# A change to a kernel

A Trainium2 kernel in Tile for eight cores. Each change is traced through the code before it is run; then its result is given, and at the end why.

## The inputs

From the reference program:

~~~python
kernel_name = 'mk_sandwich_d1_jaxref_r8_21e0ab'
~~~

The reference program's inputs, by name, type and shape, before any split over the cores:

~~~text
L0_attn_x: bfloat16 [4, 1024, 128]
L0_attn_Wq: bfloat16 [128, 128]
L0_attn_bq: bfloat16 [128]
L0_attn_Wk: bfloat16 [128, 128]
L0_attn_bk: bfloat16 [128]
L0_attn_Wv: bfloat16 [128, 128]
L0_attn_bv: bfloat16 [128]
L0_attn_Wo: bfloat16 [128, 128]
L0_attn_bo: bfloat16 [128]
L0_ffn_Wq: bfloat16 [128, 128]
L0_ffn_bq: bfloat16 [128]
L0_ffn_Wk: bfloat16 [128, 128]
L0_ffn_bk: bfloat16 [128]
L0_ffn_Wv: bfloat16 [128, 128]
L0_ffn_bv: bfloat16 [128]
L0_ffn_Wo: bfloat16 [128, 128]
L0_ffn_bo: bfloat16 [128]
L0_ffn_ln1_g: bfloat16 [128]
L0_ffn_ln1_b: bfloat16 [128]
L0_ffn_ln2_g: bfloat16 [128]
L0_ffn_ln2_b: bfloat16 [128]
L0_ffn_gate_w: bfloat16 [128, 8]
L0_ffn_gate_b: bfloat16 [8]
L0_ffn_W1: bfloat16 [8, 128, 512]
L0_ffn_b1: bfloat16 [8, 512]
L0_ffn_W2: bfloat16 [8, 512, 128]
L0_ffn_b2: bfloat16 [8, 128]
~~~

## The kernel

This version passes the check below. Parts that the changes do not touch are left out, as marked.

~~~python
import contextlib
import math
import ml_dtypes
import numpy as np
import concourse.bass as bass
from concourse import mybir
F32 = mybir.dt.float32
BF16 = mybir.dt.bfloat16
ALU = mybir.AluOpType
ACTF = mybir.ActivationFunctionType
ET = mybir.EngineType
I32 = mybir.dt.int32
GROUPS = [list(range(8))]
NB = 2
T = 1024
NQ = 256
KT = 8
H = 16
# ... lines 19 to 21 left out
NEG = -1.0e30
# ... lines 23 to 27 left out
def _tables():
# ... lines 29 to 31 left out
    for r in range(4):
# ... lines 33 to 38 left out
        for kt in range(KT):
            for j, i in enumerate(order):
                p = 128 * kt + i
                pos[r, 0, kt * 128 + j] = -(p // 64) * 64
                pos[r, 1, kt * 128 + j] = -(p % 64)
    aug = np.zeros((3, 256), np.float32)
    cb = np.zeros((128, 640), np.float32)
    cb[0:2, 512:640] = -1.0
    cb[:, 0:128] = np.eye(128)
    for g in range(2):
        for h in range(8):
            for d in range(DH):
                cb[g * 64 + h * 8 + d, 128 + g * 128 + 16 * h + d] = 1.0
# ... lines 52 to 57 left out
    s64 = 2.0 ** (-(2.0 ** -(math.log2(H) - 3)))
    slopes = np.array([s64 * s64 ** i for i in range(H)], np.float32)
# ... lines 60 to 72 left out
    return perm.astype(bf), pos.astype(bf), aug.astype(bf), cb.astype(bf), cf
def kernel(tc, ins, outs):
# ... lines 75 to 86 left out
    with contextlib.ExitStack() as es:
        cp = es.enter_context(tc.sbuf_pool(name="const", bufs=1))
        wp = es.enter_context(tc.sbuf_pool(name="work", bufs=2))
        sm = es.enter_context(tc.sbuf_pool(name="small", bufs=4))
        pp = es.enter_context(tc.sbuf_pool(name="probs", bufs=5))
        ps = es.enter_context(tc.psum_pool(name="ps", bufs=3))
# ... lines 93 to 98 stand in the diff
        ck = Clk()
        def spend(c):
            ck.ct = max(ck.ct, ck.now) + c
        class Timed:
            def __init__(self, eng, cost):
                self.eng, self.cost = eng, cost
            def __getattr__(self, name):
# ... lines 106 to 108 left out
                def call(*a, **k):
# ... lines 110 to 112 left out
                    spend(self.cost(name, ap))
# ... lines 114 to 121 left out
            return (66 + (n / 2 if n > 1024 else n)) / 960 + 0.03
        def gcost(name, ap):
            return 0.8 + 0.1 * ap.free_size() if ap.free_size() <= 16 else 0.5 + ap.free_size() * 0.002
        V_, GT = Timed(nc.vector, vcost), Timed(nc.gpsimd, gcost)
        G_, P_, A_ = nc.gpsimd, nc.tensor, nc.scalar
        def pe(c):
# ... lines 128 to 140 stand in the diff
            return t[:, 0:288].rearrange("p (q h c) -> p q h c", q=2, h=H)
        xt = [cp.tile([128, KT, 128], BF16, name=f"xt{b}") for b in range(NB)]
        def load_x(eng, b, hh):
            eng.dma_start(out=xt[b][:, 4 * hh : 4 * hh + 4, :],
                          in_=x[b, 512 * hh : 512 * hh + 512, :].rearrange("(k p) d -> p k d", p=128))
        warm = cp.tile([128, 8], F32, name="warm")
        zt = cp.tile([128, 512], BF16, name="zt")
        posr = cp.tile([128, T], BF16, name="posr")
        augK = cp.tile([128, 2, 8, 16], BF16, name="augK")
        augQ = cp.tile([128, 2, 8, 16], BF16, name="augQ")
        V_.memset(warm[:], 1.0)
        V_.memset(zt[:], 0.0)
        V_.memset(posr[:], 0.0)
        V_.memset(augK[:], 0.0)
        V_.memset(augQ[:], 0.0)
        A_.activation(out=warm[:, 0:1], in_=warm[:, 1:2], func=ACTF.Sqrt)
        hot = S("hot")
        for _ in range(11):
            P_.matmul(hot[:, 0:512], lhsT=zt[:, 0:128], rhs=zt[:], start=True, stop=True)
# ... lines 160 to 164 left out
        nc.sync.dma_start(out=posr[0:4, :], in_=pos_d[bass.ds(r_s, 1), :, :].rearrange("a p f -> (a p) f"))
        load_x(nc.sync, 0, 1)
        wr = {l + n: cp.tile([128, 128], BF16, name=l + n) for l in "af" for n in ("Wq", "Wk", "Wv", "Wo")}
        cb = cp.tile([128, 640], BF16, name="cb")
        cf = cp.tile([128, 20], F32, name="cf")
        A_.dma_start(out=wr["aWk"][:], in_=A("Wk")[:, :])
        A_.dma_start(out=wr["aWq"][:], in_=A("Wq")[:, :])
        A_.dma_start(out=cf[:], in_=cf_d[:, :])
        A_.dma_start(out=cb[:], in_=cb_d[:, :])
        G_.dma_start(out=augK[0:3, :, :, :].rearrange("p g h s -> p (g h s)"), in_=aug_d[:, :])
        G_.dma_start(out=augK[3:4, :, :, 0:8], in_=A("bk")[:].rearrange("(o g h d) -> o g h d", o=1, g=2, h=8))
        G_.dma_start(out=augQ[3:4, :, :, 0:8], in_=A("bq")[:].rearrange("(o g h d) -> o g h d", o=1, g=2, h=8))
        G_.dma_start(out=wr["aWv"][:], in_=A("Wv")[:, :])
# ... lines 178 to 186 left out
        bcs = {}
# ... lines 188 to 192 left out
        xo = [cp.tile([128, 2, 128], BF16, name=f"xo{b}") for b in range(NB)]
# ... lines 194 to 199 left out
        for n, v in [("fbo", Fi("bo")), ("l1g", Fi("ln1_g")), ("l1b", Fi("ln1_b")),
                     ("l2g", Fi("ln2_g")), ("l2b", Fi("ln2_b"))]:
# ... lines 202 to 214 left out
        ident = cb[:, 0:128]
        negm = perm[:, 128:160]
        wpad = {l + n: cp.tile([128, 2, 8, 16], BF16, name=f"{l}{n}p") for l in "af" for n in ("Wq", "Wk")}
        maskf = cp.tile([128, 8, NQ], BF16, name="maskf")
# ... lines 219 to 221 left out
        V = [[cp.tile([128, KT, H, 9], BF16, name=f"V{l}{b}") for b in range(NB)] for l in range(2)]
        Pd = {k: cp.tile([128, H, 128], BF16, name=f"Pd{k}") for k in (1, 2, 3)}
        for n in ("aWk", "aWq"):
            V_.memset(wpad[n][:], 0.0)
        G_.memset(V[0][0][:, :, :, 8:9], 1.0)
        G_.memset(mhalf[:], -0.5)
        G_.memset(ebase[:], math.e)
        def pad_w(n):
            V_.tensor_copy(wpad[n][:, :, :, 0:8], wr[n][:].rearrange("p (g h d) -> p g h d", g=2, h=8))
        def stats(src, n):
            st = sm.tile([128, 8, 6], F32, tag="st", name="st")
            mv = sm.tile([128, 8, 2], F32, tag="mv", name="mv")
            for i in range(n):
                V_.bn_stats(out=st[:, i, :], in_=src(i))
            for i in range(n):
                V_.bn_aggr(out=mv[:, i, :], in_=st[:, i, :])
            return mv
        def rstd(mv, n, act=False):
            ve = sm.tile([128, 8], F32, tag="ve", name="ve")
            V_.tensor_scalar(out=ve[:, 0:n], in0=mv[:, 0:n, 1], scalar1=EPS, scalar2=None, op0=ALU.add)
            rs = sm.tile([128, 8], F32, tag="rs", name="rs")
            if act:
                sd = sm.tile([128, 8], F32, tag="sd", name="sd")
                A_.activation(out=sd[:, 0:n], in_=ve[:, 0:n], func=ACTF.Sqrt)
                V_.reciprocal(rs[:, 0:n], sd[:, 0:n])
            else:
                GT.tensor_tensor(out=rs[:, 0:n], in0=ve[:, 0:n], in1=mhalf[:, 0:n], op=ALU.pow)
# ... lines 249 to 259 stand in the diff
            return t[:].rearrange("p g h s -> p (g h s)")
        class St:
            pass
        def new_state(l, b):
            s = St()
            s.l, s.b = l, b
            s.Kp = wp.tile([128, 2, T], BF16, tag="Kp", name="Kp")
            s.qp = wp.tile([128, 2, NQ], BF16, tag="qp", name="qp")
            s.Qm = wp.tile([128, 2, 8, NQ], BF16, tag="Qm", name="Qm")
            s.mk = sm.tile([128, 2, 2], F32, tag="mk", name="mk")
            s.mq = sm.tile([128, 2, 2], F32, tag="mq", name="mq")
            s.V = V["af".index(l)][b]
            return s
        def mm_k(s, dst, g, kT, c0, n, stop_aug=False):
            P_.matmul(dst, lhsT=flat(wpad[s.l + "Wk"])[:, 128 * g : 128 * g + 128], rhs=kT[:, c0 : c0 + n],
                      start=True, stop=s.l == "f", skip_group_check=True)
            if s.l == "a":
                P_.matmul(dst, lhsT=flat(augK)[:, 128 * g : 128 * g + 128], rhs=posr[:, c0 : c0 + n], start=False, stop=True,
                          skip_group_check=True)
        def ev_k(s, eng, src, g, c0, n):
            o = s.Kp[:, g, c0 : c0 + n]
            if s.l == "f":
                V_.tensor_scalar(out=o, in0=src, scalar1=kbf[:, g : g + 1], scalar2=None, op0=ALU.add)
            elif eng is A_:
                A_.activation(out=o, in_=src, func=ACTF.Copy)
            else:
                eng.tensor_copy(o, src)
        def mm_q(s, dst, g, qT, c0, n, first):
            P_.matmul(dst, lhsT=flat(wpad[s.l + "Wq"])[:, 128 * g : 128 * g + 128], rhs=qT, start=first, stop=s.l == "f",
                      skip_group_check=True)
            if s.l == "a":
                P_.matmul(dst, lhsT=flat(augQ)[:, 128 * g : 128 * g + 128], rhs=posr[:, 0:n], start=False, stop=True,
                          skip_group_check=True)
        def ev_q(s, src, g, c0, n):
            b = cf[:, g : g + 1] if s.l == "a" else qbf[:, g : g + 1]
            V_.tensor_scalar(out=s.qp[:, g, c0 : c0 + n], in0=src, scalar1=SCALE, scalar2=b, op0=ALU.mult, op1=ALU.add)
        def mask_q(s, g, c0, n, eng=None):
            (eng or V_).tensor_tensor(out=s.Qm[:, g, :, c0 : c0 + n], in0=s.qp[:, g, c0 : c0 + n].unsqueeze(1).to_broadcast((128, 8, n)),
                                      in1=maskf[:, :, c0 : c0 + n], op=ALU.mult)
        def mm_v(s, dst, kT, kts):
            for i, kt in enumerate(kts):
                P_.matmul(dst[:, 128 * i : 128 * i + 128], lhsT=kT[:, 128 * kt : 128 * kt + 128], rhs=wr[s.l + "Wv"][:],
                          start=(i % 4 == 0), stop=True, skip_group_check=True)
        def ev_v(s, src, kts):
            n = len(kts)
            V_.tensor_copy(s.V[:, kts[0] : kts[0] + n, :, 0:8], src[:, 0 : 128 * n].rearrange("p (k h d) -> p k h d", k=n, h=H))
        def absmax(dst, src):
            V_.tensor_reduce(out=dst, in_=src, axis=AX, op=ALU.max, apply_absolute_value=True)
        def guard(s, qts, nk, pooled, mid_work=None):
            c0, nq = 128 * qts[0], 128 * len(qts)
            mb = sm.tile([128, 2], F32, tag="mb", name="mb")
            if pooled:
                mkk = sm.tile([128, 2], F32, tag="mkk", name="mkk")
# ... lines 313 to 315 left out
            V_.tensor_tensor(out=mb[:], in0=s.mq[:, qts[0], :], in1=mkk[:] if pooled else mkk, op=ALU.mult)
            yield
            bp = M("bp")
            for g in range(2):
                P_.matmul(bp[0:1, 8 * g : 8 * g + 8], lhsT=mb[:, g : g + 1], rhs=cf[:, 11:19], start=(g == 0), stop=True,
# ... lines 321 to 324 left out
            bm = sm.tile([1, 1], F32, tag="bm", name="bm")
            V_.reduce_max(bm[:], bp[0:1, 0:16], axis=AX)
            fl = sm.tile([1, 1], I32, tag="fl", name="fl")
            V_.tensor_scalar(out=fl[:], in0=bm[:], scalar1=SAFE, scalar2=None, op0=ALU.is_gt)
            spend(0.1)
            yield
            rv = nc.values_load(fl[0:1, 0:1], engines=(ET.PE, ET.DVE), min_val=0, max_val=1)
            keep = ck.ct
            with tc.If(rv > 0, preferred_fallthrough_block=False):
                for qt in qts:
                    true_max(s, qt, nk)
                for g in range(2):
                    mask_q(s, g, c0, nq)
            ck.ct = keep
            spend(0.8)
# ... lines 340 to 346 stand in the diff
                pq = M("pq")
                po = wp.tile([128, 4, 32], BF16, tag="po", name="po")
                V_.tensor_copy(po[:], posr[:].rearrange("p (k c) -> p k c", c=128)[:, 4 * qt : 4 * qt + 4, 0:32])
                P_.matmul(pq[:, 0:1], lhsT=po[:].rearrange("p k c -> p (k c)"),
# ... lines 351 to 373 stand in the diff
            for g in range(2):
                mt = M("mt")
                P_.matmul(mt[:, 0:128], lhsT=flat(Mexp)[:, 128 * g : 128 * g + 128], rhs=ident, start=True, stop=True)
                V_.tensor_tensor(out=s.qp[:, g, qs], in0=s.qp[:, g, qs], in1=mt[:, 0:128], op=ALU.add)
        def transp_x(xn, tp):
            for i in range(4):
                P_.transpose(tp[:, 128 * i : 128 * i + 128], xn[:, i, :], perm[:, 0:128])
        def drain(gen):
            for _ in gen:
                pass
        def own(xT, hh, n):
            return xT[:].rearrange("p (k c) -> p k c", c=128)[:, 4 * hh : 4 * hh + n, 0:32]
        def act(eng_cost, **k):
            A_.activation(**k)
            ck.now += eng_cost
            ck.ct = max(ck.ct, ck.now)
# ... lines 390 to 394 left out
        xT0 = wp.tile([128, T], BF16, tag="xT", name="xT")
        xn0 = [wp.tile([128, 4, 128], BF16, tag="xn", name="xn") for _ in range(2)]
        mv0 = stats(lambda i: xt[0][:, i, :], 4)
        rs0 = rstd(mv0, 4, True)
        A_.activation(out=warm[:, 2:3], in_=warm[:, 1:2], func=ACTF.Exp)
        for i in range(4):
            norm(xn0[0][:, i, :], xt[0][:, i, :], mv0, rs0, i)
        mv1 = stats(lambda i: xt[0][:, 4 + i, :], 4)
# ... lines 403 to 409 stand in the diff
        kps = S("kps")
        for g in range(2):
            mm_k(s0, kps[:, 512 * g : 512 * g + 512], g, xT0[:], 0, 512)
        for g in range(2):
            A_.activation(out=s0.qp[:, g, 0:128], in_=qps[:, 128 * g : 128 * g + 128], func=ACTF.Identity,
                          bias=cf[:, g : g + 1], scale=SCALE)
        for g in range(2):
            ev_k(s0, A_, kps[:, 512 * g : 512 * g + 512], g, 0, 512)
        vps = S("vps")
        mm_v(s0, vps, xT0, range(0, 4))
        mask_q(s0, 1, 0, 128, G_)
        absmax(s0.mk[:, 0, 0:1], kps[:, 0:512])
        absmax(s0.mq[:, 0, :], s0.qp[:, :, 0:128])
        absmax(s0.mk[:, 0, 1:2], kps[:, 512:1024])
        drain(guard(s0, [0], 512, False, lambda: mask_q(s0, 0, 0, 128)))
        ev_v(s0, vps, range(0, 4))
        for k in (1, 2, 3):
            G_.memset(Pd[k][:, :, 0 : 32 * k], 0.0)
        G_.memset(V[0][1][:, :, :, 8:9], 1.0)
        G_.memset(Mexp[:], 0.0)
        V_.tensor_copy(maskf[:, :, 128:256], cf[:, 3:11].unsqueeze(2).to_broadcast((128, 8, 128)))
        ck.now = ck.ct = 0.0
        def prep1_second():
            s, xT = s0, xT0
            for i in range(4):
                norm(xn0[1][:, i, :], xt[0][:, 4 + i, :], mv1, rs1, i)
            yield
# ... lines 437 to 443 stand in the diff
                mm_q(s, qps[:, 128 * g : 128 * g + 128], g, own(xT, 1, 4), 128, 128, g == 0)
            pe(0.2)
            for g in (1, 0):
                ev_q(s, qps[:, 128 * g : 128 * g + 128], g, 128, 128)
            mask_q(s, 1, 128, 128, G_)
            yield
            kps = S("kps")
            for g in range(2):
                mm_k(s, kps[:, 512 * g : 512 * g + 512], g, xT[:], 512, 512)
            for g in range(2):
                act(0.48, out=s.Kp[:, g, 512:1024], in_=kps[:, 512 * g : 512 * g + 512], func=ACTF.Copy)
            mask_q(s, 0, 128, 128)
            for g in range(2):
# ... lines 457 to 491 stand in the diff
            xns = []
            for hh in range(2):
                mv = stats(lambda i: xt[b][:, 4 * hh + i, :], 4)
                rs = rstd(mv, 4)
                ck.ct -= 1.2
                xn = wp.tile([128, 4, 128], BF16, tag="xn", name="xn")
                for i in range(4):
# ... lines 499 to 514 stand in the diff
        b1c = cp.tile([128, 32], F32, name="b1c")
        cols = cp.tile([128, 8], BF16, name="cols")
        bo_bc = {}
        def consts():
            for n in ("fWk", "fWq"):
                V_.memset(wpad[n][:], 0.0)
                pad_w(n)
            for b in range(NB):
                G_.memset(V[1][b][:, :, :, 8:9], 1.0)
            tb = Mb("tb")
            P_.transpose(tb[:, 0:8], rows[:], ident[0:8, 0:8])
            P_.transpose(tb[:, 8:40], b1r[:], ident[0:32, 0:32])
            pe(0.1)
            V_.tensor_copy(cols[:, 0:4], tb[:, 0:4])
            V_.tensor_copy(b1c[:], tb[:, 8:40])
            yield
            bp = M("bpc")
            for g in range(2):
                P_.matmul(bp[:, 8 * g : 8 * g + 4], lhsT=cb[:, 128 + 128 * g : 256 + 128 * g], rhs=cols[:, 0:4],
                          start=(g == 0), stop=True, skip_group_check=True)
            pe(0.1)
            bpv = bp[:, 0:16].rearrange("p (g v) -> p g v", g=2)
            V_.tensor_scalar(out=qbf[:], in0=bpv[:, :, 1], scalar1=SCALE, scalar2=None, op0=ALU.mult)
            V_.tensor_scalar(out=kbf[:], in0=bpv[:, :, 2], scalar1=cf[:, 2:3], scalar2=None, op0=ALU.add)
            for li, l in enumerate("af"):
                bvb = cp.tile([128, 128], BF16, name="bvb" + l)
                V_.tensor_copy(bvb[:], cols[:, 3 * li : 3 * li + 1].to_broadcast((128, 128)))
                yield
                bps = M("bps")
                P_.matmul(bps[:, 0:128], lhsT=bvb[:], rhs=wr[l + "Wo"][:], start=True, stop=True)
                pe(0.1)
                t = cp.tile([128, 128], F32, name="bo_bc" + l)
                V_.tensor_tensor(out=t[:], in0=bps[:, 0:128], in1=bcs[l + "bo"][:], op=ALU.add)
                bo_bc[l] = t
                yield
        x1 = [cp.tile([128, 2, 128], F32, name=f"x1{b}") for b in range(NB)]
        y0 = [cp.tile([128, 2, 128], F32, name=f"y0{b}") for b in range(NB)]
        y0T = [cp.tile([128, NQ], BF16, name=f"y0T{b}") for b in range(NB)]
        yall = [cp.tile([128, 8, NQ], BF16, name=f"yall{b}") for b in range(NB)]
        ysel = [cp.tile([128, 4, NQ], BF16, name=f"ysel{b}") for b in range(NB)]
        accs = {}
        heads = {}
        def post_head(key):
            acc = accs[key]
            rden = sm.tile([128, 2, H], F32, tag="rden", name="rden")
            V_.reciprocal(rden[:], acc[:, :, :, 8])
            O = heads[key] = wp.tile([128, 2, H, 8], BF16, tag="O", name="O")
            V_.tensor_tensor(out=O[:], in0=acc[:, :, :, 0:8], in1=rden[:].unsqueeze(3).to_broadcast((128, 2, H, 8)), op=ALU.mult)
        def post(l, b, dst):
            O = heads[l, b]
            yield
            tp = Mb("tp")
            for q in range(2):
                P_.transpose(tp[:, 128 * q : 128 * q + 128], O[:, q, :, :].rearrange("p h d -> p (h d)"), ident)
            pe(0.15)
            OT = wp.tile([128, 256], BF16, tag="OT", name="OT")
            V_.tensor_copy(OT[:], tp[:, 0:256])
            yield
            aps = M("aps")
            for q in range(2):
                P_.matmul(aps[:, 128 * q : 128 * q + 128], lhsT=OT[:, 128 * q : 128 * q + 128], rhs=wr[l + "Wo"][:],
# ... lines 576 to 584 stand in the diff
                P_.transpose(tp[:, 128 * q : 128 * q + 128], yb[:, q, :], ident)
            pe(0.15)
            V_.tensor_copy(dst, tp[:, 0:256])
# ... lines 588 to 608 stand in the diff
        cw = [cp.tile([128, 2, NE], F32, name=f"cw{b}") for b in range(NB)]
        zacc = [cp.tile([128, 2, 128], F32, name=f"z{b}") for b in range(NB)]
# ... lines 611 to 622 stand in the diff
                P_.matmul(gp[:, 8 * q : 8 * q + 8], lhsT=hT[:, NQ * b + 128 * q : NQ * b + 128 * q + 128], rhs=gw[:],
                          start=(q == 0), stop=True, skip_group_check=True)
            pe(0.1)
            lg = sm.tile([128, 2, NE], F32, tag="lg", name="lg")
            V_.tensor_tensor(out=lg[:], in0=gp[:, 0:16].rearrange("p (q e) -> p q e", q=2),
                             in1=gb[:].unsqueeze(1).to_broadcast((128, 2, NE)), op=ALU.add)
            top = sm.tile([128, 2, 8], F32, tag="top", name="top")
            ex = sm.tile([128, 2, NE], F32, tag="ex", name="ex")
            for q in range(2):
                V_.max(top[:, q, :], lg[:, q, :])
            V_.tensor_tensor(out=ex[:], in0=lg[:], in1=top[:, :, 0:1].to_broadcast((128, 2, NE)), op=ALU.subtract)
            ee = sm.tile([128, 2, NE], F32, tag="ee", name="ee")
            GT.tensor_tensor(out=ee[:].rearrange("p q e -> p (q e)"), in0=ebase[:], in1=ex[:].rearrange("p q e -> p (q e)"),
                             op=ALU.pow)
            sel = sm.tile([128, 2, NE], F32, tag="sel", name="sel")
            V_.tensor_tensor(out=sel[:], in0=lg[:], in1=top[:, :, 1:2].to_broadcast((128, 2, NE)), op=ALU.is_ge)
            den = sm.tile([128, 2], F32, tag="den", name="den")
            V_.reduce_sum(den[:], ee[:], axis=AX)
            V_.reciprocal(den[:], den[:])
            V_.tensor_tensor(out=sel[:], in0=sel[:], in1=ee[:], op=ALU.mult)
            V_.tensor_tensor(out=cw[b][:], in0=sel[:], in1=den[:].unsqueeze(2).to_broadcast((128, 2, NE)), op=ALU.mult)
            cwb = sm.tile([128, 2, NE], BF16, tag="cwb", name="cwb")
            V_.tensor_copy(cwb[:], cw[b][:])
            yield
            ctp = Mb("ctp")
            for q in range(2):
                P_.transpose(ctp[0:8, 128 * q : 128 * q + 128], cwb[:, q, :], ident)
            pe(0.15)
            cT = sm.tile([8, 256], BF16, tag="cT", name="cT")
            V_.tensor_copy(cT[:], ctp[0:8, 0:256])
            yield
            zp = M("zp")
            for q in range(2):
                P_.matmul(zp[:, 128 * q : 128 * q + 128], lhsT=cT[:, 128 * q : 128 * q + 128], rhs=b2[:],
# ... lines 657 to 673 stand in the diff
            ov = out.rearrange("(g b) (q p r) d -> b g q p r d", b=2, q=2, r=4)
            for g in range(2):
                for q in range(2):
                    (nc.sync if (q == 0 or b == 0) else nc.scalar).dma_start(out=ov[b, g, q], in_=fall[b][:, q, 4 * g : 4 * g + 4, :])
            yield
        def pv(s, acc, Pap, kt, q, h, first):
            P_.matmul(acc[:, q, h, :], lhsT=Pap, rhs=s.V[:, kt, h, :], start=first, stop=True, skip_group_check=True)
        def get_acc(key):
            if key not in accs:
                accs[key] = accv(newacc())
                return True
            return False
        def units1(b):
            key = ("a", b)
            for q in range(2):
                for kt in range(4 * q + 4):
                    k = max(0, kt - 4 * q)
                    lo = 32 * k
                    hs = 8 if k <= 1 else 16
                    for h0 in range(0, H, hs):
                        yield unit1(key, q, kt, k, lo, hs, h0, kt >= 4 * q)
        def unit1(key, q, kt, k, lo, hs, h0, diag):
# ... lines 696 to 699 left out
            def qk():
                s = st[key]
                u.s = S()
                u.sv = u.s[:, 0 : hs * w].rearrange("p (h c) -> p h c", c=w)
                nb = 512 // w
                for i in range(hs):
                    h = h0 + i
                    g = h // 8
                    P_.matmul(u.sv[:, i, c0 : c0 + m], lhsT=s.Kp[:, g, 128 * kt : 128 * kt + 128],
                              rhs=s.Qm[:, g, h % 8, 128 * q + lo : 128 * q + 128],
                              start=(i % nb == 0), stop=True, skip_group_check=True)
                if diag:
                    for i in range(0, hs, nb):
                        n = min(nb, hs - i)
                        P_.matmul(u.sv[:, i : i + n, c0 : c0 + 32], lhsT=ident, rhs=negm.unsqueeze(1).to_broadcast((128, n, 32)),
                                  start=False, stop=True, skip_group_check=True)
            def exp():
# ... lines 717 to 722 stand in the diff
            u.qk, u.exp, u.pv = qk, exp, dopv
            u.w = (hs * m + 61) / 1200.0
            u.need = key
            return u
        def units2(b):
            for kt in range(KT):
                for h0 in range(0, H, 4):
                    yield unit2(("f", b), kt, h0)
        def unit2(key, kt, h0):
            u = St()
            def qk():
                s = st[key]
                u.s = S()
                u.sv = u.s[:].rearrange("p (h c) -> p h c", c=NQ)
                for i in range(4):
                    h = h0 + i
                    P_.matmul(u.sv[:, i, :], lhsT=s.Kp[:, h // 8, 128 * kt : 128 * kt + 128], rhs=s.Qm[:, h // 8, h % 8, :],
                              start=(i % 2 == 0), stop=True, skip_group_check=True)
            def exp():
# ... lines 742 to 747 stand in the diff
                        pv(st[key], accs[key], u.P[:, i, 128 * q : 128 * q + 128], kt, q, h0 + i, first and i == 0 and q == 0)
            u.qk, u.exp, u.pv = qk, exp, dopv
# ... lines 750 to 755 stand in the diff
            for f0 in range(0, 4, nf):
                yield unit_moe(e, t0, n, f0, nf, box, need)
        def unit_moe(e, t0, n, f0, nf, box, need):
            u = St()
            nt = n // 128
            def qk():
                u.s = S()
                u.sv = u.s[:].rearrange("p (f c) -> p f c", c=n)
                for i in range(nf):
                    f = f0 + i
                    P_.matmul(u.sv[:, i, :], lhsT=w1[:, e, 128 * f : 128 * f + 128], rhs=hT[:, t0 : t0 + n],
                              start=(i * n % 512 == 0), stop=True, skip_group_check=True)
            def exp():
                u.g1 = pp.tile([128, nf, n], BF16, tag="P", name="g1")
                for i in range(nf):
                    f = f0 + i
# ... lines 772 to 783 stand in the diff
                        V_.scalar_tensor_tensor(out=z, in0=box.yp[:, 128 * t : 128 * t + 128], scalar=cw[tt // 2][:, tt % 2, e : e + 1],
                                                in1=z, op0=ALU.mult, op1=ALU.add)
            u.qk, u.exp, u.pv = qk, exp, dopv
# ... lines 787 to 796 stand in the diff
            units.extend(us)
            return len(units) - 1
        e0 = add(units1(0))
        e1 = add(units1(1))
        e2 = add(units2(0))
        e3 = add(units2(1))
        for e in range(4):
            add(units_moe(e, 0, NQ, "early"))
        for e in range(4, 8):
            e4 = add(units_moe(e, 0, 2 * NQ, "all"))
        for e in range(4):
            e5 = add(units_moe(e, NQ, NQ, "late"))
        def qk_hold(key):
            return key
# ... lines 811 to 832 stand in the diff
                    next(side[0])
                except StopIteration:
                    side.pop(0)
        def drain_to(key):
            while key not in done and side:
                try:
                    next(side[0])
                except StopIteration:
                    side.pop(0)
                ck.now = max(ck.now, ck.ct)
        def ensure(u):
            if u.need == ("a", 0):
                if u.q1:
                    drain_to("a0b")
            else:
                drain_to(u.need)
# ... lines 849 to 852 left out
        for i in range(-LOOK, n + 1):
# ... lines 854 to 856 left out
            if 0 <= i < n:
                units[i].exp()
            if 0 <= i - 1 < n:
                units[i - 1].pv()
                side.extend(after(i - 1))
# ... lines 862 to 866 stand in the diff
~~~

## The check

Each version is built for the chip and then run in the instruction-level simulator with its race detector on. The run must end, and the outputs must be finite and agree with the reference within bounds. A version can fail by a data race, a semaphore race, a deadlock, NaN or inf, wrong values, a read of memory that it has not written, or a refusal by the build. The simulator fills memory that was never written with NaN and refuses most reads of bytes that still belong to an earlier tile. Tile gives a tile its slot at its first write; tiles of one tag take their slots in the order in which the code first writes them, while other ready work may be reordered; a deadlock over slots is found when the kernel is built.

## Change 1, to the kernel above

~~~diff
--- before.py
+++ after.py
@@ -93,6 +93,7 @@
         pa = es.enter_context(tc.psum_pool(name="pacc", bufs=1))
         pm = es.enter_context(tc.psum_pool(name="pmisc", bufs=1))
         es.enter_context(tc.manual_schedule())
+        done = {("v", "a", 0, 3)}
         class Clk:
             now = 0.0
             ct = 0.0
@@ -128,13 +129,10 @@
             spend(c + 0.3)
         def S(name="s"):
             return ps.tile([128, 1024], F32, tag="s", name=name)
-        misc = pm.tile([128, 2, 256], F32, name="misc")
-        turn = [0]
         def M(name="m"):
-            turn[0] ^= 1
-            return misc[:, turn[0], :]
+            return pm.tile([128, 512], F32, tag="m", name=name)
         def Mb(name="mb"):
-            return M().bitcast(BF16)
+            return pm.tile([128, 1024], BF16, tag="m", name=name)
         def newacc():
             return pa.tile([128, 512], F32, tag="acc", name="acc")
         def accv(t):
@@ -249,11 +247,6 @@
             return rs
         def norm(dst, src, mv, rs, i, eng=None):
             (eng or V_).tensor_scalar(out=dst, in0=src, scalar1=mv[:, i, 0:1], scalar2=rs[:, i : i + 1], op0=ALU.subtract, op1=ALU.mult)
-        def layernorm(src, dst):
-            mv = stats(lambda i: src[:, i, :], 2)
-            rs = rstd(mv, 2)
-            for q in range(2):
-                norm(dst[:, q, :], src[:, q, :], mv, rs, q)
         def bc2(t):
             return t[:].unsqueeze(1).to_broadcast((128, 2, 128))
         def flat(t):
@@ -340,7 +333,7 @@
             yield
         def true_max(s, qt, nk):
             qs = slice(128 * qt, 128 * qt + 128)
-            mx = sm.tile([128, 4, H], F32, tag="mx", name="mx")
+            mx = sm.tile([128, 2, H], F32, tag="mx", name="mx")
             neg = None
             if s.l == "a":
                 neg = wp.tile([128, T], F32, tag="neg", name="neg")
@@ -351,23 +344,23 @@
                           rhs=cb[:, 512:513], start=True, stop=True)
                 pqs = sm.tile([128, 1], F32, tag="pqs", name="pqs")
                 V_.tensor_copy(pqs[:], pq[:, 0:1])
-                for c in range(nk // 256):
+                for c in range(nk // 512):
                     pk = M("pk")
-                    P_.matmul(pk[:], lhsT=cb[:, 512:640], rhs=posr[:, 256 * c : 256 * c + 256], start=True, stop=True)
-                    V_.tensor_scalar(out=neg[:, 256 * c : 256 * c + 256], in0=pk[:], scalar1=pqs[:, 0:1], scalar2=NEG,
+                    P_.matmul(pk[:], lhsT=cb[:, 512:640], rhs=posr[:, 512 * c : 512 * c + 512], start=True, stop=True)
+                    V_.tensor_scalar(out=neg[:, 512 * c : 512 * c + 512], in0=pk[:], scalar1=pqs[:, 0:1], scalar2=NEG,
                                      op0=ALU.is_gt, op1=ALU.mult)
             for h in range(H):
-                for c in range(nk // 256):
+                for c in range(nk // 512):
                     sc = M("sc")
-                    P_.matmul(sc[:], lhsT=s.Qm[:, h // 8, h % 8, qs], rhs=s.Kp[:, h // 8, 256 * c : 256 * c + 256],
+                    P_.matmul(sc[:], lhsT=s.Qm[:, h // 8, h % 8, qs], rhs=s.Kp[:, h // 8, 512 * c : 512 * c + 512],
                               start=True, stop=True)
                     src = sc[:]
                     if s.l == "a":
-                        sb = wp.tile([128, 256], F32, tag="scs", name="scs")
-                        V_.tensor_tensor(out=sb[:], in0=sc[:], in1=neg[:, 256 * c : 256 * c + 256], op=ALU.add)
+                        sb = wp.tile([128, 512], F32, tag="scs", name="scs")
+                        V_.tensor_tensor(out=sb[:], in0=sc[:], in1=neg[:, 512 * c : 512 * c + 512], op=ALU.add)
                         src = sb[:]
                     V_.reduce_max(mx[:, c, h : h + 1], src, axis=AX)
-            for c in range(1, nk // 256):
+            for c in range(1, nk // 512):
                 V_.tensor_tensor(out=mx[:, 0, :], in0=mx[:, 0, :], in1=mx[:, c, :], op=ALU.max)
             V_.tensor_scalar(out=Mexp[:, :, :, 14], in0=mx[:, 0, :].rearrange("p (g h) -> p g h", g=2), scalar1=-1.0,
                              scalar2=None, op0=ALU.mult)
@@ -403,7 +396,7 @@
         rs1 = rstd(mv1, 4)
         tp0 = Mb("tp")
         transp_x(xn0[0], tp0)
-        A_.activation(out=xT0[:, 0:512], in_=tp0[:], func=ACTF.Copy)
+        A_.activation(out=xT0[:, 0:512], in_=tp0[:, 0:512], func=ACTF.Copy)
         qps = M("qps")
         for g in range(2):
             mm_q(s0, qps[:, 128 * g : 128 * g + 128], g, own(xT0, 0, 4), 0, 128, g == 0)
@@ -437,7 +430,7 @@
             tp = Mb("tp")
             transp_x(xn0[1], tp)
             pe(0.3)
-            V_.tensor_copy(xT[:, 512:1024], tp[:])
+            V_.tensor_copy(xT[:, 512:1024], tp[:, 0:512])
             yield
             qps = M("qps")
             for g in range(2):
@@ -457,35 +450,37 @@
                 absmax(s.mk[:, 1, g : g + 1], kps[:, 512 * g : 512 * g + 512])
             absmax(s.mq[:, 1, :], s.qp[:, :, 128:256])
             yield from guard(s, [1], 1024, True)
+            done.add("a0b")
             yield from v_side(s, xT, range(4, 8))
         def k_side(s, kT):
-            for c in range(4):
-                for g in range(2):
-                    yield
-                    kps = M("kps")
-                    mm_k(s, kps[:], g, kT[:], 256 * c, 256)
-                    pe(0.0 if c + g else 0.1)
-                    ev_k(s, V_, kps[:], g, 256 * c, 256)
-                    ck.ct -= 0.3
-            for g in range(2):
+            for g in range(2):
+                yield
+                kps = S("kps")
+                for c in range(2):
+                    mm_k(s, kps[:, 512 * c : 512 * c + 512], g, kT[:], 512 * c, 512)
+                pe(0.9 if s.l == "a" else 0.5)
+                ev_k(s, V_, kps[:], g, 0, 1024)
                 absmax(s.mk[:, 0, g : g + 1], s.Kp[:, g, :])
+                ck.ct -= 1.1
         def q_side(s, qT, eng):
+            yield
+            qps = M("qps")
+            for g in range(2):
+                mm_q(s, qps[:, NQ * g : NQ * g + NQ], g, qT, 0, NQ, g == 0)
+            pe(0.3)
             for g in (1, 0):
-                yield
-                qps = M("qps")
-                mm_q(s, qps[:], g, qT, 0, NQ, True)
-                pe(0.1)
-                ev_q(s, qps[:], g, 0, NQ)
+                ev_q(s, qps[:, NQ * g : NQ * g + NQ], g, 0, NQ)
+            for g in (1, 0):
                 mask_q(s, g, 0, NQ, eng if g == 1 else None)
             absmax(s.mq[:, 0, :], s.qp[:])
         def v_side(s, kT, kts):
-            for i in range(0, len(kts), 2):
-                yield
-                vps = M("vps")
-                mm_v(s, vps, kT, kts[i : i + 2])
-                pe(0.1)
-                ev_v(s, vps, kts[i : i + 2])
-                ck.ct -= 0.3
+            n = len(kts)
+            yield
+            vps = S("vps")
+            mm_v(s, vps, kT, kts)
+            pe(0.5)
+            ev_v(s, vps, kts)
+            done.add(("v", s.l, s.b, kts[-1]))
         def prep1(b):
             s = st["a", b] = new_state("a", b)
             xT = wp.tile([128, T], BF16, tag="xT", name="xT")
@@ -499,16 +494,16 @@
                     norm(xn[:, i, :], xt[b][:, 4 * hh + i, :], mv, rs, i, G_)
                 xns.append(xn)
             spend(1.5)
+            yield
+            tp = Mb("tp")
             for hh in range(2):
-                yield
-                tp = Mb("tp")
-                transp_x(xns[hh], tp)
-                pe(0.3)
-                V_.tensor_copy(xT[:, 512 * hh : 512 * hh + 512], tp[:])
-                spend(0.5)
+                transp_x(xns[hh], tp[:, 512 * hh : 512 * hh + 512])
+            pe(0.5)
+            V_.tensor_copy(xT[:], tp[:])
             yield from q_side(s, own(xT, 0, 8), G_)
             yield from k_side(s, xT)
             yield from guard(s, [0, 1], T, False)
+            done.add((s.l, s.b))
             yield from v_side(s, xT, range(0, 8))
         qbf = cp.tile([128, 2], F32, name="qbf")
         kbf = cp.tile([128, 2], F32, name="kbf")
@@ -576,9 +571,7 @@
                           start=(q == 0), stop=True, skip_group_check=True)
             pe(0.15)
             V_.tensor_tensor(out=dst[:], in0=aps[:, 0:256].rearrange("p (q d) -> p q d", q=2), in1=bc2(bo_bc[l]), op=ALU.add)
-        def to_T(src, dst, name):
-            yb = wp.tile([128, 2, 128], BF16, tag="yb", name=name)
-            V_.tensor_copy(yb[:], src[:])
+        def to_T(yb, dst):
             yield
             tp = Mb("tp")
             for q in range(2):
@@ -588,21 +581,34 @@
         def mid(b):
             a = wp.tile([128, 2, 128], F32, tag="a", name="a")
             yield from post("a", b, a)
-            layernorm(a, a)
-            V_.tensor_tensor(out=x1[b][:], in0=a[:], in1=xo[b][:], op=ALU.add)
-            layernorm(x1[b], y0[b])
-            yield from to_T(y0[b], y0T[b][:], "y0b")
+            mv = stats(lambda i: a[:, i, :], 2)
+            rs = rstd(mv, 2)
+            for q in range(2):
+                V_.tensor_scalar(out=a[:, q, :], in0=a[:, q, :], scalar1=mv[:, q, 0:1], scalar2=None, op0=ALU.subtract)
+            for q in range(2):
+                V_.scalar_tensor_tensor(out=x1[b][:, q, :], in0=a[:, q, :], scalar=rs[:, q : q + 1], in1=xo[b][:, q, :],
+                                        op0=ALU.mult, op1=ALU.add)
+            mv = stats(lambda i: x1[b][:, i, :], 2)
+            rs = rstd(mv, 2)
+            yb = wp.tile([128, 2, 128], BF16, tag="yb", name="yb")
+            for q in range(2):
+                norm(yb[:, q, :], x1[b][:, q, :], mv, rs, q)
+            yield from to_T(yb, y0T[b][:])
             t0 = ck.ct
             with tc.collective(replica_groups=GROUPS, shared_outs=[yall[b][:]], sems=1) as cc:
                 cc.remote_dma_broadcast_einops(yall[b][:], y0T[b][:], remote_sem=cc.sems[0], repeat="R p f -> S p R f")
                 cc.wait_inc(cc.sems[0], 16, acquire=[yall[b][:]])
             s = st["f", b] = new_state("f", b)
             yield from q_side(s, y0T[b][:], None)
+            for q in range(2):
+                norm(y0[b][:, q, :], x1[b][:, q, :], mv, rs, q)
+            G_.tensor_tensor(out=y0[b][:], in0=y0[b][:], in1=bc2(bcs["l1b"]), op=ALU.add)
             ck.ct = max(ck.ct, t0 + EXCH)
             V_.tensor_copy(ysel[b][:], yall[b][:, bass.ds(g4_v, 4), :])
             kT = ysel[b][:].rearrange("p r t -> p (r t)")
             yield from k_side(s, kT)
             yield from guard(s, [0, 1], T, False)
+            done.add((s.l, s.b))
             yield from v_side(s, kT, range(0, 8))
         h_ = [cp.tile([128, 2, 128], F32, name=f"h{b}") for b in range(NB)]
         hT = cp.tile([128, 2 * NQ], BF16, name="hT")
@@ -611,12 +617,20 @@
         def mid2(b):
             a = wp.tile([128, 2, 128], F32, tag="a", name="a2")
             yield from post("f", b, a)
-            layernorm(a, a)
-            V_.tensor_tensor(out=a[:], in0=a[:], in1=bc2(bcs["l1g"]), op=ALU.mult)
-            V_.tensor_tensor(out=a[:], in0=a[:], in1=bc2(bcs["l1b"]), op=ALU.add)
-            V_.tensor_tensor(out=h_[b][:], in0=a[:], in1=y0[b][:], op=ALU.add)
-            yield
-            yield from to_T(h_[b], hT[:, NQ * b : NQ * b + NQ], "hb")
+            mv = stats(lambda i: a[:, i, :], 2)
+            rs = rstd(mv, 2)
+            for q in range(2):
+                V_.scalar_tensor_tensor(out=a[:, q, :], in0=a[:, q, :], scalar=mv[:, q, 0:1], in1=bcs["l1g"][:],
+                                        op0=ALU.subtract, op1=ALU.mult)
+            hb = wp.tile([128, 2, 128], BF16, tag="yb", name="hb")
+            for q in range(2):
+                V_.scalar_tensor_tensor(out=hb[:, q, :], in0=a[:, q, :], scalar=rs[:, q : q + 1], in1=y0[b][:, q, :],
+                                        op0=ALU.mult, op1=ALU.add)
+            yield from to_T(hb, hT[:, NQ * b : NQ * b + NQ])
+            done.add(("h", b == 1))
+            for q in range(2):
+                V_.scalar_tensor_tensor(out=h_[b][:, q, :], in0=a[:, q, :], scalar=rs[:, q : q + 1], in1=y0[b][:, q, :],
+                                        op0=ALU.mult, op1=ALU.add)
             yield
             gp = M("gp")
             for q in range(2):
@@ -657,17 +671,27 @@
                           start=(q == 0), stop=True, skip_group_check=True)
             pe(0.15)
             V_.tensor_copy(zacc[b][:], zp[:, 0:256].rearrange("p (q d) -> p q d", q=2))
-            yield
+            G_.tensor_tensor(out=h_[b][:], in0=h_[b][:], in1=bc2(bcs["l2b"]), op=ALU.add)
+            done.add(("z", b))
         fin = [cp.tile([128, 2, 128], BF16, name=f"fin{b}") for b in range(NB)]
         fall = [cp.tile([128, 2, 8, 128], BF16, name=f"fall{b}") for b in range(NB)]
         def final(b):
             a = wp.tile([128, 2, 128], F32, tag="a", name="za")
-            layernorm(zacc[b], a)
-            V_.tensor_tensor(out=a[:], in0=a[:], in1=bc2(bcs["l2g"]), op=ALU.mult)
-            V_.tensor_tensor(out=a[:], in0=a[:], in1=bc2(bcs["l2b"]), op=ALU.add)
-            V_.tensor_tensor(out=a[:], in0=a[:], in1=h_[b][:], op=ALU.add)
-            layernorm(a, a)
-            V_.tensor_tensor(out=fin[b][:], in0=a[:], in1=x1[b][:], op=ALU.add)
+            mv = stats(lambda i: zacc[b][:, i, :], 2)
+            rs = rstd(mv, 2, b == 1)
+            for q in range(2):
+                V_.scalar_tensor_tensor(out=a[:, q, :], in0=zacc[b][:, q, :], scalar=mv[:, q, 0:1], in1=bcs["l2g"][:],
+                                        op0=ALU.subtract, op1=ALU.mult)
+            for q in range(2):
+                V_.scalar_tensor_tensor(out=a[:, q, :], in0=a[:, q, :], scalar=rs[:, q : q + 1], in1=h_[b][:, q, :],
+                                        op0=ALU.mult, op1=ALU.add)
+            mv = stats(lambda i: a[:, i, :], 2)
+            rs = rstd(mv, 2, b == 1)
+            for q in range(2):
+                V_.tensor_scalar(out=a[:, q, :], in0=a[:, q, :], scalar1=mv[:, q, 0:1], scalar2=None, op0=ALU.subtract)
+            for q in range(2):
+                V_.scalar_tensor_tensor(out=fin[b][:, q, :], in0=a[:, q, :], scalar=rs[:, q : q + 1], in1=x1[b][:, q, :],
+                                        op0=ALU.mult, op1=ALU.add)
             with tc.collective(replica_groups=GROUPS, shared_outs=[fall[b][:]], sems=1) as cc:
                 cc.remote_dma_broadcast_einops(fall[b][:], fin[b][:], remote_sem=cc.sems[0], repeat="R p q f -> S p q R f")
                 cc.wait_inc(cc.sems[0], 16, acquire=[fall[b][:]])
@@ -717,6 +741,7 @@
                 u.P = pp.tile([128, 8, 128], BF16, tag="P", name="P")[:] if k == 0 else Pd[k][:, h0 : h0 + hs, :]
                 A_.activation(out=u.P[:, :, lo:128], in_=u.sv[:, :, c0 : c0 + m], func=ACTF.Exp)
             def dopv():
+                drain_to(("v", "a", key[1], 7 if key[1] == 1 or kt >= 4 else 3))
                 first = get_acc(key)
                 for i in range(hs):
                     pv(st[key], accs[key], u.P[:, i, :], kt, q, h0 + i, first and i == 0)
@@ -742,6 +767,7 @@
                 u.P = pp.tile([128, 4, NQ], BF16, tag="P", name="P2")
                 A_.activation(out=u.P[:], in_=u.sv, func=ACTF.Exp)
             def dopv():
+                drain_to(("v", "f", key[1], 7))
                 first = get_acc(key)
                 for i in range(4):
                     for q in range(2):
@@ -750,6 +776,7 @@
             u.w = 0.905
             u.need = key
             return u
+        nyp = [0]
         def units_moe(e, t0, n, need):
             nf = 1024 // n
             box = St()
@@ -772,12 +799,15 @@
                     A_.activation(out=u.g1[:, i, :], in_=u.sv[:, i, :], func=ACTF.Gelu, bias=b1c[:, 4 * e + f : 4 * e + f + 1])
             def dopv():
                 if f0 == 0:
-                    box.yp = M("yp") if need == "late" else newacc()
+                    nyp[0] ^= need != "early"
+                    box.yp = M("yp") if nyp[0] else newacc()
                 for t in range(nt):
                     for i in range(nf):
                         P_.matmul(box.yp[:, 128 * t : 128 * t + 128], lhsT=u.g1[:, i, 128 * t : 128 * t + 128],
                                   rhs=w2[:, e, f0 + i, :], start=(t == 0 and f0 + i == 0), stop=(f0 + i == 3), skip_group_check=True)
                 if f0 + nf == 4:
+                    for b in range(t0 // NQ, (t0 + n + NQ - 1) // NQ):
+                        drain_to(("z", b))
                     for t in range(nt):
                         tt = t0 // 128 + t
                         z = zacc[tt // 2][:, tt % 2, :]
@@ -787,10 +817,6 @@
             u.w = 1.43 if nf == 4 else 1.15
             u.need = ("h", t0 + n > NQ)
             return u
-        done = set()
-        def mark(key, gen):
-            yield from gen
-            done.add(key)
         units = []
         hooks = {}
         def add(us):
@@ -811,22 +837,20 @@
         def after(i):
             if i == e0:
                 post_head(("a", 0))
-                return [mark(("f", 0), mid(0))]
+                return [mid(0)]
             if i == e1:
                 post_head(("a", 1))
-                return [mark(("f", 1), mid(1))]
+                return [mid(1)]
             if i == e2:
                 post_head(("f", 0))
-                return [mark(("h", False), mid2(0))]
+                return [mid2(0)]
             if i == e3:
                 post_head(("f", 1))
-                return [mark(("h", True), mid2(1))]
+                return [mid2(1)]
             if i == e4:
                 return [final(0)]
             return []
-        done.add("a0")
-        half_gen = mark("a0b", prep1_second())
-        side = [half_gen, mark(("a", 1), prep1(1)), consts()]
+        side = [prep1_second(), prep1(1), consts()]
         def step_side():
             while side and ck.ct <= ck.now + 0.35:
                 try:
@@ -862,5 +886,6 @@
             if 0 <= i < n:
                 ck.now += units[i].w
                 step_side()
+        A_.activation(out=warm[:, 4:5], in_=warm[:, 1:2], func=ACTF.Sqrt)
         drain_to(None)
         drain(final(1))
~~~

### Trace

**Step 1. Hunks in order.**
- `done` moves to the top, seeded with `("v","a",0,3)`.
- `misc` and its two half-bank views go; `M` and `Mb` become tiles of tag "m" in `pm`, `bufs=1`, one bank.
- `layernorm` is removed.
- `true_max` goes to 512-wide chunks, `mx` to `[128,2,H]`.
- `tp0[:]` and `tp[:]` become `[:, 0:512]`.
- `k_side` and `v_side` move to `S` tiles; `q_side` uses one `M` for both g; marks are added to `done`.
- `prep1` transposes both halves into one `Mb`.
- `mid`, `mid2` and `final` use fused `scalar_tensor_tensor`; `y0` is formed late.
- `dopv` of units1, units2 and MoE call `drain_to`.
- `yp` alternates between `M` and `newacc` through `nyp`.
- `mark` is removed; a closing Sqrt activation is added.

**Step 2. PSUM space.** `ps` has 3 slots of 4096 B, 6 banks. `pacc` has one bank, `pm` has one: F32 512 and BF16 1024 are both 2048 B. The total is 8 banks of 8, which fits.

**Step 3. Accumulation flags in `q_side`.** Is g = 1 safe with `first` false? The Trainium skill's PSUM page says a `first_mm` matmul clears the bits of the whole bank. The g = 0 matmul clears 512 columns and its aug matmul adds on 0:256. The g = 1 matmul finds clear bits on 256:512 and overwrites; its aug matmul adds. The groups use disjoint columns, so the values hold. In `k_side` each 512-column half is its own bank with `start=True`. In `mm_v` with 8 tiles, `i % 4 == 0` starts each bank. Values hold there too.

**Step 4. `true_max`.** With nk = 512 there is c = 0 only; with 1024, c = 0 and 1, inside `mx[:, 0:2]`. `sc` is 512 F32, one bank. Each `pk`, `sc` and `mt` is read before the next `M`. `neg` is covered over 0:nk.

**Step 5. `done` keys.** `need` for units2 is `("f", b)`, added by `mid` after the guard; `("a",1)` by `prep1`; `"a0b"` by `prep1_second`; `("h", False/True)` by `mid2`. The `dopv` keys are `("v","a",0,3)`, seeded; `("v","a",0,7)`, from `range(4,8)`; `("v","a",1,7)` and `("v","f",b,7)`, from `range(0,8)`; and `("z", b)`, by `mid2`. Every key has a writer.

**Step 6. `S` slots used by side work.** A side step that takes `S("kps")` writes it and reads it out before the next yield, so it holds no slot across units. `LOOK` is in a left-out line. With three slots, and qk of `i + LOOK` presumably issued before exp of `i` (lines 854 to 856 are left out), a LOOK of 2 leaves one slot free for the side tile.

**Step 7. Operands of the fused lines.** `scalar=mv[:, q, 0:1]` and `rs[:, q:q+1]` are `[P,1]` SBUF operands on VectorE. The GpSimd adds read and write SBUF only. `mv` and `rs` in `mid` are read once more after `q_side`; "small" has 4 slots, and between come `mb` and `fl` tags at most, not "mv" or "rs". `y0` is written before `mid2` reads it, and Tile orders it with `G_.tensor_tensor`. Nothing breaks here.

**Step 8. Tag "m" with one slot: who keeps a tile across a yield or a unit?** `qps`, `aps`, `gp`, `ctp`, `zp` and `bp` are all read out inside the step that writes them. The one tile living over two units is `box.yp`. For "early", `nyp` stays 0, so `newacc()` is used, and `nf = 1024 // 256 = 4` gives one unit per expert. For "all", n = 512, nf = 2, with two units per expert: f0 = 0 and f0 = 2. The first "all" expert flips `nyp` to 1, so `box.yp = M("yp")`.

**Step 9. What may run between `M("yp")` and its last read?** In the second unit, after the matmuls and before the `scalar_tensor_tensor` that reads `box.yp`, stands `drain_to(("z", b))` for b in `range(0, (0 + 512 + 255) // 256)`, that is b = 0 and 1. If `("z",1)` is not in `done`, this traces the rest of `mid2(1)`, which writes `M("gp")`, `Mb("ctp")`, `M("zp")`. Each needs the only "m" slot, still held by `yp`. So the question is whether `mid2(1)` is finished before that expert's first pv.

**Step 10. Progress of `mid2(1)` by the clock.** Let A = e3 + 5 be the first "all" unit, and take LOOK = 2.
- Iteration e3+1: `after(e3)` adds `mid2(1)`. Then `now` grows by 1.43; `step_side` runs the empty step and the `tp` step (about 0.8) and stops.
- Iteration e3+2: the `aps` step runs, about 3.5 with a pow on GpSimd (0.8 + 0.1·2).
- Iteration e3+3: `ensure(units[A])` needs `("h", True)`, so `drain_to` runs `to_T` and halts at the yield before `gp`, with `now = ct`. Pv of an early unit adds two VectorE costs of about 0.23. `now += 1.43`; `step_side` runs the `gp` step: pe 0.4, ten or more VectorE operations near 0.11, and the pow of 16 elements, 0.8 + 1.6 = 2.4. `ct` is about 3.9 ahead.
- Iteration e3+4: +0.46, −1.43, about 2.9 ahead.
- Iteration e3+5: +0.46, −1.15, about 2.2 ahead; the test `ck.ct <= ck.now + 0.35` fails.
- Iteration e3+6: pv(A) takes `M("yp")`. `ctp` and `zp` are not traced yet. −1.15 leaves about 1.1, so `step_side` does nothing.
- Iteration e3+7: pv(A+1) writes `yp` and calls `drain_to(("z",1))`, which traces the `ctp` transposes.

**Step 11. Does another LOOK change that?** With LOOK = 1 `mid2(1)` is no further along. With 3 the gap is still about 1.3 when pv(A) is reached. Early pv calls drain only `("z",0)`. A margin of well over half a microsecond stands each way, though part of the cost helper is left out.

**Step 12. Can reordering untie it?** `ctp` waits for the release of `yp`, which follows the `scalar_tensor_tensor` reading `yp`. That instruction has `in1=z` in `zacc[1]` for the later t, written by the copy of `zp`. `zp` comes from matmuls on `cT`, which is the copy of `ctp`. So `ctp` waits for `yp`'s read and that read waits for `ctp`. The cycle is in data dependencies and the slot, not only in queue order.

**Step 13. Remaining places.** `newacc` for "early" holds "acc" while `drain_to(("z",0))` runs, and `mid2` takes no "acc" tile; that case is free of the problem. `post_head(("f",1))` reads the last acc before the first early `newacc`. `final` takes no `M` tile. The added Sqrt writes one column of `warm`.

**Step 14. Weighing.** No race, bad flag or illegal operand came up. The one fault is the slot cycle between `yp` and `ctp`, which the build would meet when it allocates slots. It rests on the modelled clock, whose margin is comfortable. The forecast is a deadlock.

Verdict before the run: it deadlocks (chance of passing: 11 in 100).

### Result

The version deadlocked.

~~~text
concourse.bass_interp.DeadlockException: Deadlock detected!
Tile ctp_3971 (needed by I-3972, InstMatmult from kernel.py::663) is waiting for a slot of tag 'm' of pool 'pmisc' (bufs=1); all of that tag's slots are held by yp_3948.
If the tiles on a line above must be live at the same time, raise bufs= for their tag or give some of them another tag.
Core 0, ins I-3973, InstMatmult from kernel.py::663 deadlocked waiting for instruction I-3972, InstMatmult from kernel.py::663 to start in instruction I-3973
Core 0, ins I-3975, InstTensorCopy from kernel.py::115 deadlocked waiting for instruction I-3973, InstMatmult from kernel.py::663 to complete in instruction I-3975
Core 0, ins I-3975, InstTensorCopy from kernel.py::115 deadlocked waiting for instruction I-3972, InstMatmult from kernel.py::663 to complete in instruction I-3975
Core 0, ins I-3977, InstMatmult from kernel.py::670 deadlocked waiting for instruction I-3975, InstTensorCopy from kernel.py::115 to complete in instruction I-3977
Core 0, ins I-3977, InstMatmult from kernel.py::670 deadlocked waiting for instruction I-3973, InstMatmult from kernel.py::663 to start in instruction I-3977
Core 0, ins I-3977, InstMatmult from kernel.py::670 deadlocked waiting for instruction I-3972, InstMatmult from kernel.py::663 to start in instruction I-3977
Core 0, ins I-3978, InstMatmult from kernel.py::670 deadlocked waiting for instruction I-3975, InstTensorCopy from kernel.py::115 to complete in instruction I-3978
Core 0, ins I-3978, InstMatmult from kernel.py::670 deadlocked waiting for instruction I-3977, InstMatmult from kernel.py::670 to start in instruction I-3978
Core 0, ins I-3979, InstTensorCopy from kernel.py::115 deadlocked waiting for instruction I-3977, InstMa
~~~

## Trying a fix

Step 9 already found this fault. The message's yp_3948 is the "all" expert's `box.yp = M("yp")`, holding the only slot (bufs=1) of tag 'm' in 'pmisc'; ctp_3971, needed by I-3972, is traced later by the added `drain_to(("z", b))`. The repair tried here traces `mid2` to its end before `yp` takes the slot.

~~~diff
--- before.py
+++ after.py
@@ -800,4 +800,6 @@
             def dopv():
                 if f0 == 0:
+                    for b in range(t0 // NQ, (t0 + n + NQ - 1) // NQ):
+                        drain_to(("z", b))
                     nyp[0] ^= need != "early"
                     box.yp = M("yp") if nyp[0] else newacc()
@@ -807,6 +809,4 @@
                                   rhs=w2[:, e, f0 + i, :], start=(t == 0 and f0 + i == 0), stop=(f0 + i == 3), skip_group_check=True)
                 if f0 + nf == 4:
-                    for b in range(t0 // NQ, (t0 + n + NQ - 1) // NQ):
-                        drain_to(("z", b))
                     for t in range(nt):
                         tt = t0 // 128 + t
~~~

Each expert now drains the `mid2` work before taking `yp`, so `gp`, `ctp` and `zp` are written and read first, and `zacc` is still written before its accumulation. Between the two "all" units only `final(0)` can follow in `side`, and it takes no "m" tile. No tile or byte is added. The remaining risk is a fault hidden behind the deadlock, such as a race or wrong values in the fused lines; none was found in the printed code. Chance of passing: 87 in 100.

The patched version passed the check.

The run confirms that the deadlock is gone and that no further fault shows in the check; the patched version was not run on a chip. The patch cures the fault for the check. It gives up tracing the first unit's matmuls ahead of the undrained `mid2` steps. The forecast's "only `final(0)` can follow" is wrong: `if i == e4` adds it after the last "all" unit, so `side` is empty between an expert's two units.

## Why change 1 failed

The message reports the wait: `ctp` needs a slot of tag 'm', and `yp` holds the only one. It is cut off before the reader of `yp`; the printed code gives the rest of the cycle, as step 12 traces it. No reordering frees a slot whose last reader depends on the waiting tile.

Before the change, `M` returned halves of one standing tile, `misc`, so no call waited for a slot. `mark(("h", True), mid2(1))` also added the key only after the whole of `mid2(1)`, so every "all" unit came after `ctp` and `zp`.

On a chip. The build stops while the instructions are being ordered, so no program exists and nothing reaches a chip.

The trace in hindsight. Steps 8, 9 and 12 decided it: `yp` in the "m" slot, the drain before its read, and the data cycle. The clock of step 10 recounts: 0.4 + 10 × about 0.115 + 2.4 is about 3.9, then 2.9, 2.2 and 1.1.

Step 7 is false in a detail: "between come `mb` and `fl` tags at most". Between the second `stats` of `mid` and the late `norm` into `y0`, `new_state` calls for `mk` and `mq`, and `q_side` writes `mq`; the guard with `mb` and `fl` runs later. The slots still suffice.

Step 6 and the LOOK values of steps 10 and 11 rested on left-out lines, as did `bp` in step 8. The result settles that `ctp` was still untaken when `yp` held the slot.

To carry over. When a tile stays live across steps and its tag may have no other slot free, check every generator that may be resumed before its last read, and whether it first writes a tile of that same tag which that read depends on.
